# Transformer block with modulated rotary attention and a top-8 mixture of experts

A Trainium2 kernel in Tile, and a series of changes to it. Each change is traced through the code, then its result is given.

The kernel treats 16 batches of 512 tokens as 64 head groups of four heads. `attend` emits, for each head group, the score matmuls and exponentials of that group, the `late` weighted sums of the previous one and the row maxima of the one two ahead. Generators held by `Steps` emit preparation, `shift`, collection, projection, routing and placement in between, ordered by rank and by an estimate of engine time. Routed tokens are scattered into zeroed DRAM rows `xg`, taken in quads of four blocks through the expert matmuls into `yg`, then gathered and summed with a shared expert. Tile derives the semaphores from the accesses and grants slots per tag; `in_order` adds a chain on the Pool engine, and `need` forces steps out where a consumer is about to be emitted.

## The inputs

The reference program's inputs, by name, type and shape:

~~~text
L0_attn_x: float32 [16, 512, 128]
L0_attn_qkv_w: float32 [384, 128]
L0_attn_qkv_b: float32 [384]
L0_attn_proj_w: float32 [128, 128]
L0_attn_proj_b: float32 [128]
L0_ffn_router_w: float32 [160, 128]
L0_ffn_expert_bias: float32 [160]
L0_ffn_w_gate: float32 [160, 64, 128]
L0_ffn_w_down: float32 [160, 128, 64]
L0_ffn_w_gate_shared: float32 [64, 128]
L0_ffn_w_down_shared: float32 [128, 64]
L0_c: float32 [16, 128]
L0_wmod: float32 [128, 768]
~~~

## The kernel

This version passes the check below. Parts that the changes do not touch are left out, as marked.

~~~python
from contextlib import ExitStack
from collections import deque
from types import SimpleNamespace
import concourse.bass as bass
import concourse.tile as tile
from concourse import mybir
from concourse._compat import with_exitstack
FP = mybir.dt.float32
BF = mybir.dt.bfloat16
I32 = mybir.dt.int32
AF = mybir.ActivationFunctionType
ALU = mybir.AluOpType
AX = mybir.AxisListType
PSUM = bass.MemoryType.PSUM
SA, CA, GA, SB, CB, GB = range(6)
NB = 16
S = 512
D = 128
P = 128
NBLK = S // P
H = 16
HD = 8
HP = 32
GH = P // HP
NG = H // GH
NREP = 4
MROW = 96
VW = 168
E = 160
I = 64
NC = E * I // P
GROUPS = (7, 7, 2)
TOPK = 8
FAR = 1e30
TINY = 1e-30
LAG = 5
PACE, PACE_SLOTS = 1.55, 0.7
AFTER, LATER, AHEAD, SLACK = 0.8, 4.0, 3.0, 3.0
URGENT = 3
EPS = 1e-5
TOPK_EPS = 1e-9
ROUTED = 2.5
SCALE = HD ** -0.5
def slot_blocks(batches):
    return TOPK * NBLK * batches + NC
NKM = slot_blocks(max(GROUPS))
def heads_of(v):
    return v[:, :, 0 : H * (HD + 1)].rearrange("p n (h e) -> p n h e", e=HD + 1)
@with_exitstack
def block_kernel(ctx: ExitStack, tc: tile.TileContext, t: dict, out: bass.AP):
    nc = tc.nc
    PE, SP = mybir.EngineType.PE, mybir.EngineType.SP
# ... lines 53 to 55 left out
    const = ctx.enter_context(tc.tile_pool(name="const", bufs=1))
    sb = ctx.enter_context(tc.tile_pool(name="sb", bufs=1))
# ... lines 58 to 60 left out
    def load(name, shape, dt=FP, rows=False, pool=const):
        dst = pool.tile(shape, dt, tag=name, name=name)
        nc.sync.dma_start(out=dst, in_=t[name].partition_broadcast(P) if rows else t[name])
        return dst
    def mm(out_, lhsT, rhs, start=True, stop=True, share=1):
        steps.last = nc.tensor.matmul(out_, lhsT=lhsT, rhs=rhs, start=start, stop=stop).ins
        n = 1
        for d in rhs.shape[1:]:
            n *= d
        steps.work(max(n, 64) * (4 if rhs.dtype == FP else 1) / share / 2400)
    def turned(out_, in_, ident):
        steps.last = nc.tensor.transpose(out_, in_, ident).ins
        steps.work(0.11 if in_.dtype == FP else 0.06)
    xs = {}
    def fetch_x(b):
        xs[b] = sb.tile([P, NBLK, D], FP, tag="x", name="x", bufs=5)
        nc.sync.dma_start(out=xs[b], in_=t["x"][b].rearrange("(n p) d -> p n d", p=P))
    fetch_x(0)
    with tc.tile_pool(name="pmod", bufs=1, space=PSUM) as pp, tc.tile_pool(
        name="smod", bufs=1
    ) as sp:
# ... lines 82 to 85 left out
        gated = const.tile([D, NB], FP, tag="gated", name="gated")
        pb_ = pp.tile([D, 1], FP)
# ... lines 88 to 90 left out
        bias3 = const.tile([3, E], BF, tag="bias3", name="bias3")
        three_ = sp.tile([1, 3, E], BF)
# ... lines 93 to 99 left out
    sa = attn.enter_context(tc.tile_pool(name="attn", bufs=1))
    now.ps = attn.enter_context(tc.tile_pool(name="attn_ps", bufs=1, space=PSUM))
# ... lines 102 to 113 left out
    def load_rest():
        c.wrout = load("wroutT", [D, E])
        c.wgs = load("wgsT", [D, I])
        c.wds = load("wdsT", [I, D])
        c.bias_p = load("bias_p", [NC, 2])
        c.ones = load("ones", [P, 1])
        c.earlier = load("earlier", [P, P], BF)
        c.many = load("many", [1, P], BF)
        c.pairs = load("pairs", [NC, 2, NC])
        c.spread = load("spread", [NC, 2, E])
        c.table = load("table", [P, 2, NKM])
    eps = const.tile([P, 1], FP, tag="eps", name="eps")
    nc.vector.memset(eps, EPS)
    minus = const.tile([P, 1], FP, tag="minus", name="minus")
    nc.vector.memset(minus, -1.0)
    zeros = const.tile([P, 2, D], FP, tag="zeros", name="zeros")
    nc.vector.memset(zeros, 0.0)
    def bank2():
        return now.ps.tile([P, 2, S], FP, tag="s", name="s", bufs=now.pairs)
    def bank(shape=None, dt=FP):
        return now.ps.tile(shape or [P, S], dt, tag="o", name="o", bufs=1)
    stat = const.tile([P, 2, NB * NBLK, 2], FP, tag="stat", name="stat")
    def moments(kind, b, blocks):
        for j in blocks:
            six = sb.tile([P, 6], FP, tag="six", name="six", bufs=2)
            vec.bn_stats(six, xs[b][:, j, :])
            vec.bn_aggr(stat[:, kind, b * NBLK + j, :], six)
    def invert(kind, b):
        s = stat[:, kind, b * NBLK : (b + 1) * NBLK, 1]
        act.activation(s, s, AF.Ln, bias=eps)
        act.activation(s, s, AF.Exp, scale=-0.5)
    def offsets(kind, b):
        m = stat[:, kind, b * NBLK : (b + 1) * NBLK, 0]
        s = stat[:, kind, b * NBLK : (b + 1) * NBLK, 1]
        vec.scalar_tensor_tensor(m, m, -1.0, s, ALU.mult, ALU.mult)
    def normalize(y, kind, b):
        for j in range(NBLK):
            n = b * NBLK + j
            act.activation(
                y[:, j, :],
                xs[b][:, j, :],
                AF.Identity,
                bias=stat[:, kind, n, 0:1],
                scale=stat[:, kind, n, 1:2],
            )
    NO_SYNC = mybir.DependencyInfo(mybir.DependencyClass.NoSync, mybir.DependencyReason.DATA)
    SYNC = mybir.DependencyInfo(mybir.DependencyClass.Sync, mybir.DependencyReason.DATA)
    fence = const.tile([1, 8], FP, tag="fence", name="fence")
    behind = []
    def in_order(ins):
        if behind:
            tc.add_manual_dep(ins, behind[-1].name, NO_SYNC, reason="order of issue")
        behind.append(ins)
    def paced():
        mark = nc.gpsimd.memset(fence, 0.0).ins
        if steps.last is not None:
            tc.add_manual_dep(mark, steps.last.name, SYNC, reason="pace")
        in_order(mark)
    def side(op, *args):
        in_order(getattr(nc.gpsimd, op)(*args).ins)
        return LATER
    reps = []
    for i in range(NREP):
        pair = [
            sa.tile([P, GH, S], BF, tag=f"{side_}rep{i}", name=f"{side_}rep{i}") for side_ in "qk"
# ... lines 179 to 184 left out
    vs = [sa.tile([P, NBLK, VW], FP, tag=f"v{i}", name=f"v{i}") for i in range(3)]
# ... lines 186 to 190 left out
    def prepare(b):
# ... lines 192 to 198 left out
        xn = sa.tile([P, NBLK, D], FP, tag="xn", name="xn")
        normalize(xn, 0, b)
        yield
        pt = bank2()[:, 0, :]
        for j in range(NBLK):
            turned(pt[:, j * P : (j + 1) * P], xn[:, j, :], c.ident)
        hT = sa.tile([D, S], FP, tag="hT", name="hT")
        act.activation(
            hT, pt, AF.Identity, bias=mod[:, SA, b : b + 1], scale=mod[:, CA, b : b + 1]
        )
        for work in (rotate(b, 0, hT), rotate(b, 1, hT), values(b, hT)):
            steps.add(3, work, AFTER)
        yield
    def rotate(b, side_, hT):
        pq = bank2()
        rot = sa.tile([P, 2, S], FP, tag="rot", name="rot", bufs=2)
        for n in range(2):
            mm(pq[:, n, :], c.wqk[:, n, side_, :], hT)
        for n in range(2):
            vec.scalar_tensor_tensor(
                rot[:, n, :],
                pq[:, n, :],
                c.bqk[:, n, side_ : side_ + 1],
                c.turn[:, n, :],
                ALU.add,
                ALU.mult,
            )
        yield
        r = rot[:, 0, :]
        vec.tensor_tensor(r, r, rot[:, 1, :], ALU.add)
        three = sa.tile([P, 3, S], BF, tag="three", name="three", bufs=2)
        act.copy(three[:, 0, :], r)
        yield
        yield side("tensor_tensor", r, r, three[:, 0, :], ALU.subtract)
        act.copy(three[:, 1, :], r)
        yield
        yield side("tensor_tensor", three[:, 2, :], r, three[:, 1, :], ALU.subtract)
        to = parts[b % 3]
        for i in range(3):
            if side_ == 0:
                out_ = to[0].rearrange("g (d i) t -> (g d) i t", i=3)[:, i, :]
            else:
                out_ = to[1][:, HD * i : HD * (i + 1), :]
            nc.sync.dma_start(out=out_, in_=three[:, i, :])
        done[b] = done.get(b, 0) + 1
    def values(b, hT):
        pv = bank2()[:, 0, :].rearrange("p (j d) -> p j d", d=D)
        for j in range(NBLK):
            mm(pv[:, j, :], hT[:, j * P : (j + 1) * P], c.wv)
        act.copy(
            heads_of(vs[b % 3])[:, :, :, 0:HD], pv.rearrange("p j (h d) -> p j h d", d=HD)
        )
        done[b] = done.get(b, 0) + 1
        yield
    def fetch(gg):
        b, g = divmod(gg, NG)
        q, k = (rep[0 : 9 * HD].rearrange("r h t -> r (h t)") for rep in reps[gg % NREP])
        of = parts[b % 3]
        nc.sync.dma_start(out=k, in_=of[1, g].unsqueeze(1).broadcast_to([3 * HD, 3, GH * S]))
        for j in range(3):
            nc.sync.dma_start(out=q[3 * HD * j : 3 * HD * (j + 1)], in_=of[0, g])
    def scores(gg, heads, spans, keys):
        q, k = reps[gg % NREP]
        s = bank2().rearrange("p a t -> p (a t)").rearrange("p (h t) -> p h t", h=len(heads))
        n_bank = len(heads) // 2
        for a, h in enumerate(heads):
            for m, (i, c0) in enumerate(spans):
                first = m == 0 and a % n_bank == 0
                blk = slice(i * P, (i + 1) * P)
                if keys:
                    mm(s[:, a, c0 : c0 + S - P * i], k[:, h, blk], q[:, h, i * P : S], first, False)
                else:
                    n = P * (i + 1)
                    mm(
                        s[:, a, c0 : c0 + n], q[0:MROW, h, blk], k[0:MROW, h, 0:n], first, False
                    )
        mask = c.mask_k if keys else c.mask_q
        for a in range(2):
            if len(heads) == 4:
                c0 = 0 if keys else P
                mm(s[:, 2 * a : 2 * a + 2, c0 : c0 + P], c.identb, mask, False, True)
            elif len(spans) == 2:
                c0 = 0 if keys else 2 * P
                to = s[:, a, c0 : c0 + 2 * P].rearrange("p (n t) -> p n t", n=2)
                mm(to, c.identb, mask, False, True)
            else:
                c0 = 0 if keys else S - P
                mm(s[:, a, c0 : c0 + P], c.identb, mask[:, 0, :], False, True)
        return s
    mins = {}
    def maxima(gg, heads, spans):
        if gg not in mins:
            mins[gg] = sa.tile([P, NBLK, GH], FP, tag="mins", name="mins", bufs=3)
        s = scores(gg, heads, spans, False)
        for i, c0 in spans:
            vec.tensor_reduce(
                mins[gg][:, i, heads.start : heads.stop],
                s[:, :, c0 : c0 + P * (i + 1)],
                AX.X,
                ALU.max,
                negate=True,
            )
    MAXIMA = (
# ... lines 302 to 307 left out
    def shift(gg):
        m = mins.pop(gg)
        ms = sa.tile([P, NBLK, 3, GH], BF, tag="ms", name="ms", bufs=2)
        act.copy(ms[:, :, 0, :], m)
        yield
        vec.tensor_tensor(m, m, ms[:, :, 0, :], ALU.subtract)
        act.copy(ms[:, :, 1, :], m)
        yield
        vec.tensor_tensor(ms[:, :, 2, :], m, ms[:, :, 1, :], ALU.subtract)
        yield "o"
        pm = bank([3 * GH, S], BF)
        for j in range(NBLK):
            turned(pm[:, j * P : (j + 1) * P], ms[:, j].rearrange("p i h -> p (i h)"), c.identb)
        mT = sa.tile([3 * GH, S], BF, tag="mT", name="mT", bufs=2)
        act.copy(mT, pm)
        q = reps[gg % NREP][0]
        for i in range(3):
            nc.sync.dma_start(out=q[MROW + i : MROW + i + 1], in_=mT[GH * i : GH * (i + 1), :])
        shifted.add(gg)
    shifted = set()
    WEIGHTS = {0: (0, 0), 3: (1, 0), 1: (1, P), 2: (2, 0)}
    EXPS = (
# ... lines 330 to 335 left out
    pts = [
        sa.tile([P, GH, n], FP, tag=f"pT{i}", name=f"pT{i}") for i, n in enumerate((S, S, 2 * P))
    ]
    def exponentials(gg, heads, spans):
        s = scores(gg, heads, spans, True)
        pT = pts[WEIGHTS[spans[0][0]][0]]
        act.activation(pT[:, heads.start : heads.stop, :], s, AF.Exp, scale=SCALE)
    def weighted(gg, i, av):
        b, g = divmod(gg, NG)
        which, c0 = WEIGHTS[i]
        for r in range(GH):
            at = (GH * g + r) * (HD + 1)
            mm(
                av[HP * r : HP * (r + 1), i * P : S],
                vs[b % 3][:, i, at : at + HP],
                pts[which][:, r, c0 : c0 + S - P * i],
                i == 0,
                i == 2,
                share=GH,
            )
    def collect(g, avs, att):
# ... lines 357 to 360 left out
        rs = sb.tile([P, NBLK, GH], FP, tag="rs", name="rs")
        vec.reciprocal(rs, wide_[:, :, :, HD])
        n = HD * GH
        vec.tensor_tensor(
            att[:, :, g * n : (g + 1) * n].rearrange("p j (h d) -> p j h d", d=HD),
            wide_[:, :, :, 0:HD],
            rs.unsqueeze(3).broadcast_to([P, NBLK, GH, HD]),
            ALU.mult,
        )
    def project(b, att):
        pt = bank2()[:, 0, :]
        for j in range(NBLK):
            turned(pt[:, j * P : (j + 1) * P], att[:, j, :], c.ident)
        aT = sb.tile([D, S], FP, tag="gT", name="aT")
        act.copy(aT, pt)
        yield
        py = bank2()[:, 0, :]
        mm(py, c.wproj, aT)
        yT = sb.tile([D, S], FP, tag="gT", name="yT")
        act.activation(
            yT, py, AF.Identity, bias=gated[:, b : b + 1], scale=mod[:, GA, b : b + 1]
        )
        yield
        pt = bank2()[:, 0, :]
        for j in range(NBLK):
            turned(pt[:, j * P : (j + 1) * P], yT[:, j * P : (j + 1) * P], c.ident)
        vec.tensor_tensor(xs[b], xs[b], pt.rearrange("p (j d) -> p j d", d=D), ALU.add)
        nc.sync.dma_start(out=rest[b], in_=xs[b])
    rest = [tc.dram_tile([P, NBLK, D], FP, name=f"rest{b}") for b in range(NB)]
    rows = [tc.dram_tile([P, NBLK, D], FP, name=f"rows{b}") for b in range(NB)]
    class Group:
        def __init__(self, g):
            self.g, self.size, self.first = g, GROUPS[g], sum(GROUPS[:g])
            self.tb = NBLK * self.size
            self.nk = slot_blocks(self.size)
            self.nq = self.nk // 4
            self.scale = sb.tile([P, self.tb], FP, tag=f"scale{g}", name="scale")
            self.idx = sb.tile([P, self.tb, TOPK], I32, tag=f"idx{g}", name="idx")
            self.shift = sb.tile([P, self.nk, 2], FP, tag=f"shift{g}", name="shift")
            self.pid = sb.tile([1, self.nq, 9], I32, tag=f"pid{g}", name="pid")
            self.m, self.before = [], []
            self.xg = tc.dram_tile([self.nk * P, D], FP, name=f"xg{g}")
            self.yg = tc.dram_tile([self.nk * P, D], FP, name=f"yg{g}")
        def clear(self, k):
            view = self.xg.rearrange("(p n) d -> p n d", p=P)[:, k : k + 4, :]
            nc.sync.dma_start(
                out=view.rearrange("p (a n) d -> p a n d", a=2),
                in_=zeros.unsqueeze(1).broadcast_to([P, 2, 2, D]),
            )
    def route(gr, i):
        b = gr.first + i
        for j in range(0, NBLK, 2):
            moments(1, b, (j, j + 1))
            yield
        invert(1, b)
        pr = bank2()[:, 0, 0 : 2 * D].rearrange("p (n d) -> p n d", d=D)
        for n, kind in enumerate((SB, CB)):
            mm(pr[:, n, :], mod[:, kind, b : b + 1].broadcast_to([D, P]), c.ident)
        row = sb.tile([P, 2, D], FP, tag="row", name="row")
        act.copy(row, pr)
        yield
        offsets(1, b)
        yield
        h = sb.tile([P, NBLK, D], FP, tag="h", name="h")
        normalize(h, 1, b)
        xs.pop(b)
        yield
        full = [P, NBLK, D]
        side("tensor_tensor", h, h, row[:, 1:2, :].broadcast_to(full), ALU.mult)
        yield side("tensor_tensor", h, h, row[:, 0:1, :].broadcast_to(full), ALU.add) + 1.5
        nc.sync.dma_start(out=rows[b], in_=h)
        pt = bank2()[:, 0, :]
        for j in range(NBLK):
            turned(pt[:, j * P : (j + 1) * P], h[:, j, :], c.ident)
        hT = sb.tile([D, S], FP, tag="hT2", name="hT2")
        act.copy(hT, pt)
        yield
        pl = bank2()[:, :, 0 : 2 * E]
        for j in range(NBLK):
            to = pl[:, j // 2, j % 2 * E : (j % 2 + 1) * E]
            mm(to, hT[:, j * P : (j + 1) * P], c.wrout, j % 2 == 0, False)
            mm(to, c.onesb[0:3, :], bias3, False, j % 2 == 1)
        key = sb.tile([P, NBLK, E], FP, tag="prob", name="prob")
        act.activation(
            key.rearrange("p (a j) e -> p a (j e)", a=2), pl, AF.Exp, scale=-1.0
        )
        act.activation(key, key, AF.Identity, bias=minus, scale=-1.0)
        yield
        top = sb.tile([P, NBLK, TOPK], FP, tag="top", name="top")
        for j in range(NBLK):
            vec.max(top[:, j, :], key[:, j, :])
            vec.match_replace(
                out=key[:, j, :], in_to_replace=top[:, j, :], in_values=key[:, j, :], imm_value=1.0
            )
            if j % 2:
                yield
        m = sb.tile([P, NBLK, E], BF, tag="m", name="m", bufs=max(GROUPS) + 2)
        vec.tensor_scalar(m, key, 0.0, None, ALU.is_gt)
        gr.m.append(m)
        yield
        before = sb.tile([P, E], BF, tag="before", name="before", bufs=max(GROUPS) + 3)
        if i == 0:
            vec.memset(before, 0.0)
            gr.before.append(before)
            before = sb.tile([P, E], BF, tag="before", name="before", bufs=max(GROUPS) + 3)
        two = sb.tile([P, 2, E], BF, tag="two", name="two")
# ... lines 467 to 477 left out
    def place(gr):
        tmp = lambda shape, dt, tag: sb.tile(shape, dt, tag=tag, name=tag)
# ... lines 480 to 497 left out
        for a in range(2):
            mm(pe[:, a : a + 1], c.pairs[:, a, :], num[:, 2:3])
        edge = tmp([NC, 2], FP, "edge")
        vec.tensor_copy(edge, pe)
        vec.tensor_scalar(num[:, 3:4], edge[:, 0:1], float(P), None, ALU.mult)
# ... lines 503 to 505 left out
        pb = bank([1, E])
        for n, col in enumerate((3, 0)):
            mm(pb, num[:, col : col + 1], c.spread[:, n, :], n == 0, n == 1)
        first = tmp([1, 2, E], I32, "first")
        digits = tmp([1, 2, E], BF, "digits")
        vec.tensor_scalar(first[:, 0, :], pb, 1.0, None, ALU.add)
        vec.tensor_scalar(first[:, 1, :], first[:, 0, :], 255, None, ALU.bitwise_and)
        vec.tensor_scalar(first[:, 0, :], first[:, 0, :], 8, None, ALU.logical_shift_right)
        vec.tensor_copy(digits, first)
        yield "o"
        pair = tmp([NC, 2, NKM], FP, "of")
        ended, of = pair[:, 0, :nk], pair[:, 1, :nk]
        vec.tensor_scalar(ended, blocks[:NC, :], edge[:, 1:2], None, ALU.is_ge)
# ... lines 519 to 521 left out
        pp_ = bank([1, nk])
        mm(pp_, c.ones[:NC, :], ended)
        pid = gr.pid[:, : gr.nq, :]
        four = pp_.rearrange("o (q j) -> o q j", j=4)
        vec.tensor_scalar(pid[:, :, 1:5], four, float(NC - 1), None, ALU.min)
        vec.tensor_scalar(pid[:, :, 0:1], four[:, :, 0:1], float(NC - 4), None, ALU.min)
        vec.tensor_tensor(
            pid[:, :, 5:9],
            pid[:, :, 1:5],
            pid[:, :, 0:1].broadcast_to([1, gr.nq, 4]),
            ALU.subtract,
        )
        yield
        for i in range(gr.size):
            m = gr.m[i]
            eight = tmp([P, NBLK, TOPK], FP, "eight")
            key = tmp([P, NBLK, E], FP, "key")
            pk = bank2()[:, :, 0 : 2 * E]
            for j in range(NBLK):
                terms = [(c.onesb, gr.before[i]), (c.earlier, m[:, j, :])]
                terms += [(c.onesb, m[:, e, :]) for e in range(j)]
                terms += [(c.many, digits[:, 0, :]), (c.onesb[0:1, :], digits[:, 1, :])]
                for n, (w, r) in enumerate(terms):
                    to = pk[:, j // 2, j % 2 * E : (j % 2 + 1) * E]
                    mm(to, w, r, j % 2 == 0 and n == 0, j % 2 == 1 and n == len(terms) - 1)
            vec.tensor_tensor(
                key.rearrange("p (a j) e -> p a (j e)", a=2),
                pk,
                m.rearrange("p (a j) e -> p a (j e)", a=2),
# ... lines 551 to 553 left out
            for j in range(NBLK):
                vec.max(eight[:, j, :], key[:, j, :])
            yield
            at = gr.idx[:, NBLK * i : NBLK * (i + 1), :]
            low = tmp([P, 2, NBLK, TOPK], I32, "low")
            vec.tensor_scalar(at, eight, 1.0, None, ALU.subtract)
            vec.tensor_scalar(low[:, 0], at, P - 1, 2, ALU.bitwise_and, ALU.logical_shift_left)
            vec.tensor_scalar(low[:, 1], at, 7, 3, ALU.logical_shift_right, ALU.bitwise_and)
            vec.tensor_scalar(at, at, -4 * P, None, ALU.bitwise_and)
# ... lines 563 to 582 left out
    def look_ahead():
        if scatters:
            gr, i = scatters.popleft()
            h = sb.tile([P, NBLK, D], FP, tag="hs", name="hs", bufs=2)
            nc.sync.dma_start(out=h, in_=rows[gr.first + i])
            next_rows.append((gr, i, h))
# ... lines 589 to 613 left out
    class Quad:
        def __init__(self, gr, q):
            self.gr, self.q = gr, q
            self.rows = slice(4 * q * P, 4 * (q + 1) * P)
        def numbers(self, engine, at, n, top):
            return nc.values_load_multi_w_load_instructions(
                self.gr.pid[0:1, self.q, at : at + n],
                engines=[engine],
                min_val=0,
                max_val=top,
                skip_runtime_bounds_check_because="it counts pairs, and is clipped",
            )[1]
        def load(self):
            self.xs = moe.sb.tile([P, 4, D], FP, tag="xs", name="xs", bufs=4)
            nc.sync.dma_start(
                out=self.xs, in_=self.gr.xg[self.rows, :].rearrange("(p n) d -> p n d", n=4)
            )
            (p0,) = self.numbers(SP, 0, 1, NC - 4)
            self.wd = moe.sb.tile([P, 4, D], FP, tag="wd", name="wd", bufs=7)
            nc.sync.dma_start(out=self.wd, in_=t["wdT"][:, bass.ds(p0, 4), :])
        def turn(self):
            self.pids = self.numbers(PE, 1, 4, NC - 1)
            pt = now.ps.tile([P, S], FP, tag="turn", name="turn")
            for j in range(4):
                turned(pt[:, j * P : (j + 1) * P], self.xs[:, j, :], c.ident)
            self.xT = moe.sb.tile([P, S], FP, tag="xT", name="xT", bufs=2)
            act.copy(self.xT, pt)
        def up(self):
            self.pu = bank2().rearrange("p a (j n) -> p (a j) n", j=2)
            for j in range(4):
                mm(
                    self.pu[:, j, 0 : P + 2],
                    self.xT[:, j * P : (j + 1) * P],
                    wg[:, bass.ds(self.pids[j], 1), :].rearrange("p o n -> p (o n)"),
                )
            z = moe.sb.tile([P, 4, 2], FP, tag="z", name="z", bufs=2)
            self.zi = moe.sb.tile([P, 4, 2], FP, tag="zi", name="zi", bufs=3)
            zp = self.pu[:, :, P : P + 2]
            vec.tensor_tensor(z, zp, self.gr.shift[:, 4 * self.q : 4 * self.q + 4, :], ALU.add)
            vec.tensor_scalar(self.zi, z, 0.0, TINY, ALU.is_equal, ALU.mult)
            vec.tensor_tensor(zp, z, self.zi, ALU.add)
            vec.reciprocal(self.zi, zp)
            self.u = moe.sb.tile([P, 4, P + 2], FP, tag="su", name="su", bufs=3)
            act.activation(self.u, self.pu[:, :, 0 : P + 2], AF.Silu)
        def weigh(self):
            vec.tensor_tensor(self.zi, self.zi, self.u[:, :, P : P + 2], ALU.mult)
            hw = self.u[:, :, 0:P].rearrange("p n (a i) -> p n a i", a=2)
            vec.tensor_tensor(
                hw, hw, self.zi.unsqueeze(3).broadcast_to([P, 4, 2, I]), ALU.mult
            )
        def back(self):
            self.at = self.numbers(PE, 5, 4, 3)
            pt = now.ps.tile([P, S], FP, tag="back", name="back")
            for j in range(4):
                turned(pt[:, j * P : (j + 1) * P], self.u[:, j, 0:P], c.ident)
            self.hT = moe.sb.tile([P, S], FP, tag="hwT", name="hwT", bufs=2)
            act.copy(self.hT, pt)
        def down(self):
            py = now.ps.tile([P, S], FP, tag="down", name="down")
            for j in range(4):
                mm(
                    py[:, j * D : (j + 1) * D],
                    self.hT[:, j * P : (j + 1) * P],
                    self.wd[:, bass.ds(self.at[j], 1), :].rearrange("p o n -> p (o n)"),
                )
            y = moe.sb.tile([P, 4, D], FP, tag="y", name="y", bufs=3)
            nc.scalar.copy(y.rearrange("p n d -> p (n d)"), py)
            nc.sync.dma_start(
                out=self.gr.yg[self.rows, :].rearrange("(p n) d -> p n d", n=4), in_=y
            )
    residual = {}
    def shared_expert(b):
        xr = moe.sb.tile([P, NBLK, D], FP, tag="xr", name="xr", bufs=4)
        nc.sync.dma_start(out=xr, in_=rest[b])
        h = moe.sb.tile([P, NBLK, D], FP, tag="hr", name="hr")
        nc.sync.dma_start(out=h, in_=rows[b])
        yield "o"
        pg = bank([P, D])
        mm(pg, mod[:, GB, b : b + 1].broadcast_to([D, P]), c.ident)
        gate = moe.sb.tile([P, D], FP, tag="gate", name="gate", bufs=4)
        act.copy(gate, pg)
        yield "o"
        pt = bank()
        for j in range(NBLK):
            turned(pt[:, j * P : (j + 1) * P], h[:, j, :], c.ident)
        hT = moe.sb.tile([D, S], FP, tag="hrT", name="hrT")
        act.copy(hT, pt)
        wdg = moe.sb.tile([I, D], FP, tag="wdg", name="wdg")
        vec.tensor_tensor(wdg, c.wds, gate[0:I, :], ALU.mult)
        yield "o"
        ph = bank()[:I, :]
        mm(ph, c.wgs, hT)
        us = moe.sb.tile([I, S], FP, tag="us", name="us")
        act.activation(us, ph, AF.Silu)
        yield "o"
        py = bank([P, NBLK, D])
        for j in range(NBLK):
            mm(py[:, j, :], us[:, j * P : (j + 1) * P], wdg)
        vec.tensor_tensor(xr, xr, py, ALU.add)
        residual[b] = xr, gate
    gathers, sums = deque(), deque()
    def gathering():
        while True:
            while not gathers:
                yield None
            gr, i, j = gathers.popleft()
            got = moe.sb.tile([P, TOPK, D], FP, tag="got", name="got", bufs=LAG + 2)
            for k in range(TOPK):
# ... lines 722 to 733 left out
    def combine(gr, i, j, got):
        b = gr.first + i
        xr, gate = residual[b]
        for n in (4, 2, 1):
            vec.tensor_tensor(got[:, 0:n, :], got[:, 0:n, :], got[:, n : 2 * n, :], ALU.add)
        vec.scalar_tensor_tensor(
            got[:, 2, :],
            got[:, 0, :],
            gr.scale[:, NBLK * i + j : NBLK * i + j + 1],
            gate,
            ALU.mult,
            ALU.mult,
        )
        vec.tensor_tensor(xr[:, j, :], xr[:, j, :], got[:, 2, :], ALU.add)
        if j == NBLK - 1:
            nc.sync.dma_start(out=out[b].rearrange("(n p) d -> p n d", p=P), in_=xr)
    NGG = NB * NG
    groups = [Group(g) for g in range(len(GROUPS))]
    clears = deque((gr, k) for gr in groups for k in range(0, gr.nk, 4))
    wg = const.tile([D, NC, P + 2], FP, tag="wg", name="wg")
    placed, atts, collected = set(), {}, set()
    def stream(*sources):
        return next((s for s in map(next, sources) if s is not None), None)
    scatter = scattering()
    class Pacer:
        def __init__(self, pace, *sources):
            self.pace, self.sources, self.due = pace, sources, steps.now
        def __call__(self):
            while steps.now >= self.due:
                self.due = max(self.due, steps.now - 4 * self.pace) + self.pace
                if stream(*self.sources) is None:
                    break
    def collecting(gg, avs):
        b, g = divmod(gg, NG)
        if g == 0:
            atts[b] = sb.tile([P, NBLK, D], FP, tag="att", name="att")
        collect(g, avs, atts[b])
        collected.add(gg)
        if g == NG - 1:
            steps.add(2, projecting(b), AFTER)
        yield
    def projecting(b):
        yield from project(b, atts.pop(b))
        (gr,) = (gr for gr in groups if gr.first <= b < gr.first + gr.size)
        steps.add(4, routing(gr, b - gr.first), AFTER)
    def routing(gr, i):
        yield from route(gr, i)
        if i == gr.size - 1:
            steps.add(5, placing(gr), AFTER, "o")
    def placing(gr):
        while gr.g and gr.g - 1 not in placed:
            yield "o"
        yield from place(gr)
        placed.add(gr.g)
    def need(there):
        while not there():
            if not steps.tick():
                steps.skip()
    class Behind:
        gg = av = None
    behind_ = Behind()
    def late(i):
        gg, av = behind_.gg, behind_.av
        if gg is None:
            return
        weighted(gg, i, av)
        if i == 2:
            need(lambda: gg == 0 or gg - 1 in collected)
            avs = sb.tile([P, S], FP, tag="avs", name="avs")
            act.copy(avs, av)
            steps.add(1, collecting(gg, avs), steps.behind() + AFTER, "o")
    def attend(gg, pacer):
        def e(n):
            return lambda: exponentials(gg, *EXPS[n])
        def m(n):
            return lambda: gg + 2 < NGG and maxima(gg + 2, *MAXIMA[n])
        def w(i):
            return lambda: late(i)
        def first():
            behind_.gg, behind_.av = gg, now.ps.tile([P, S], FP, tag="av", name="av")
            weighted(gg, 0, behind_.av)
        order = (e(0), m(0), w(1), e(1), m(1), w(3), e(2), m(2), w(2), e(3), m(3), e(4), first, m(4))
        need(lambda: gg in shifted)
        for n, item in enumerate(order):
            item()
            if n % 5 == 2 and clears:
                gr, k = clears.popleft()
                gr.clear(k)
            steps.tick()
            pacer()
        if gg + NREP < NGG:
            need(lambda: done.get((gg + NREP) // NG) == 3)
            fetch(gg + NREP)
    nc.scalar.preload_act_table_set("natural_log_exp_and_others")
    fetch_x(1)
    fetch_x(2)
    load_rest()
    steps.add(3, prepare(0))
    need(lambda: done.get(0) == 3)
    fetch(0)
    fetch(1)
    steps.add(3, prepare(1))
    for gg in range(2):
        for heads, spans in MAXIMA:
            maxima(gg, heads, spans)
            steps.tick()
        if gg == 0:
            steps.add(0, shift(0))
            fetch(2)
            fetch(3)
    need(lambda: done.get(1) == 3)
    pacer = Pacer(PACE, scatter)
    for gg in range(NGG):
        b, g = divmod(gg, NG)
        if g == 0 and b + 2 < NB:
            steps.add(3, prepare(b + 2))
        if g == 2 and b + 3 < NB:
            need(lambda: b < 2 or b - 2 not in xs)
            fetch_x(b + 3)
        if gg + 1 < NGG:
            steps.add(0, shift(gg + 1), AFTER)
        attend(gg, pacer)
        k = (gg - 41) // 2
        if gg % 2 and 0 <= k < 8:
            sl = slice(k * NC // 8, (k + 1) * NC // 8)
            nc.sync.dma_start(out=wg[:, sl, :], in_=t["wgT"][:, sl, :])
    for i in (1, 3, 2):
        late(i)
        steps.tick()
    attn.close()
    moe.sb = ctx.enter_context(tc.tile_pool(name="moe", bufs=1))
    now.ps = ctx.enter_context(tc.tile_pool(name="moe_ps", bufs=1, space=PSUM))
    now.pairs = 2
    gather = gathering()
    pacer = Pacer(PACE_SLOTS, scatter, gather)
    quads = [Quad(gr, q) for gr in groups for q in range(gr.nq)]
    shares = deque((gr.first + i) for gr in groups for i in range(gr.size))
    shared_last, gathered_last = None, -1
    def prepare_sums():
        nonlocal shared_last, gathered_last
        if gathers:
            gathered_last = gathers[0][0].first + gathers[0][1]
        if shares and shares[0] <= gathered_last + 1 and (
            shared_last is None or shared_last in residual
        ):
            shared_last = shares.popleft()
            steps.add(1, shared_expert(shared_last))
    def add_up(most):
        while len(sums) > most:
            b = sums[0][0].first + sums[0][1]
            while b not in residual:
                prepare_sums()
                if not steps.tick():
                    steps.skip()
            combine(*sums.popleft())
    for i in range(-2, len(quads) + 5):
        for stage, q in (
            ("load", i + 2),
            ("turn", i),
            ("weigh", i - 2),
            ("up", i - 1),
            ("back", i - 3),
            ("down", i - 4),
        ):
            if not 0 <= q < len(quads):
                continue
            quad = quads[q]
            if stage == "load" and quad.q == 0:
                need(lambda: quad.gr.g in placed)
                while left[quad.gr.g]:
                    stream(scatter)
            getattr(quad, stage)()
# ... lines 906 to 917 left out
    def __init__(self, engine, steps, name):
        self.engine, self.steps, self.name = engine, steps, name
        self.rate, self.fixed = (960, 0.15) if name == "vec" else (1200, 0.22)
    def __getattr__(self, op):
        def call(*args, **kwargs):
            n = 1
            for a in (*args, *kwargs.values()):
                k = 1
                for d in getattr(a, "shape", ())[1:]:
                    k *= d
                n = max(n, k)
            us = n / self.rate * (6 if op == "reciprocal" else 1) + self.fixed
            self.steps.follow(self.name, us)
            return getattr(self.engine, op)(*args, **kwargs)
        return call
class Steps:
    def __init__(self):
        self.now = self.free = 0.0
        self.ends = {"vec": 0.0, "act": 0.0}
        self.all, self.last = [], None
    def work(self, us):
        self.now = max(self.now + us, *(e - AHEAD for e in self.ends.values()))
    def follow(self, name, us):
        self.ends[name] = max(self.ends[name], self.now + 0.3) + us
    def behind(self):
        return max(0.0, max(self.ends.values()) - self.now)
    def add(self, rank, steps, delay=0.0, kind=None):
        self.all.append([rank, self.now + delay, kind, steps])
        self.all.sort(key=lambda s: s[0])
    def tick(self, most=2):
        ran = 0
        for s in list(self.all):
            if ran == most:
                break
            if s[1] > self.now or (s[2] == "o" and self.free > self.now):
                continue
            if s[0] > URGENT and self.behind() > SLACK and self.now - s[1] < 2 * AHEAD:
                continue
            what = next(s[3], self)
            after = self.now + self.behind()
            if s[2] == "o":
                self.free = after + 0.3
            if what is self:
                self.all.remove(s)
            else:
                s[1] = after + (what if isinstance(what, float) else AFTER)
                s[2] = what if what == "o" else None
            ran += 1
        return ran
    def skip(self):
        self.now = max(
            self.now + 0.1, min(max(s[1], self.free if s[2] else 0.0) for s in self.all)
        )
def modulation(nc, t, const, pp, sp):
    cT = sp.tile([D, NB], FP, name="cT")
    wmod = sp.tile([D, 6 * D], FP, name="wmod")
    nc.sync.dma_start(out=cT, in_=t["cT"])
    nc.sync.dma_start(out=wmod, in_=t["wmod"])
    mod = const.tile([D, 6, NB], FP, tag="mod", name="mod")
    sc = sp.tile([D, NB], FP)
    nc.scalar.activation(sc, cT, AF.Silu)
    pm = pp.tile([D, 6, NB], FP)
# ... lines 980 to 986 left out
    for k in (GA, GB):
        g = mod[:, k, :]
        sign = sp.tile([D, NB], FP)
        nc.vector.tensor_scalar(sign, g, 0.0, 2.0, ALU.is_ge, ALU.mult)
        nc.vector.tensor_scalar(sign, sign, 1.0, None, ALU.subtract)
        mag = sp.tile([D, NB], FP)
# ... lines 993 to 997 left out
_OUT = (NB, S, D)
def _dims():
    import numpy as np
    return np.tile(np.repeat(np.arange(HD), GH), NG)
def _constants():
# ... lines 1003 to 1021 left out
    return {
# ... lines 1023 to 1033 left out
        "table": np.stack(
            [np.tile(block, (P, 1)), slot[:, None] + P * block[None, :]], 1
# ... lines 1036 to 1041 left out
def kernel(**inputs):
# ... lines 1043 to 1077 left out
    for name, v in arrays.items():
        v = np.ascontiguousarray(v)
        given[f"in_{name}"] = v
        aps[name] = nc.dram_tensor(
            f"in_{name}", v.shape, mybir.dt.from_np(v.dtype), kind="ExternalInput"
        ).ap()
    out = nc.dram_tensor("out", _OUT, FP, kind="ExternalOutput").ap()
# ... lines 1085 to 1089 left out
~~~

## The check

Each version is built for the chip and then run in the instruction-level simulator with its race detector on. The run must end, and the outputs must be finite and agree with the reference within bounds. A version can fail by a data race (a PSUM bank conflict among them), a semaphore race, a deadlock, NaN or inf, wrong values, a read of memory that it has not written, or a refusal by the build. The simulator fills memory that was never written with NaN and refuses most reads of bytes that still belong to an earlier tile. Tile gives a tile its slot at its first write; tiles of one tag take their slots in the order in which the code first writes them, while other ready work may be reordered; a deadlock over slots is found when the kernel is built.

## Change 1, to the kernel above

~~~diff
--- before.py
+++ after.py
@@ -29,12 +29,12 @@
 E = 160
 I = 64
 NC = E * I // P
-GROUPS = (7, 7, 2)
+GROUPS = (6, 5, 3, 2)
 TOPK = 8
 FAR = 1e30
 TINY = 1e-30
 LAG = 5
-PACE, PACE_SLOTS = 1.55, 0.7
+PACE, PACE_SLOTS = 1.3, 0.6
 AFTER, LATER, AHEAD, SLACK = 0.8, 4.0, 3.0, 3.0
 URGENT = 3
 EPS = 1e-5
@@ -308,11 +308,9 @@
     def shift(gg):
         m = mins.pop(gg)
         ms = sa.tile([P, NBLK, 3, GH], BF, tag="ms", name="ms", bufs=2)
-        act.copy(ms[:, :, 0, :], m)
-        yield
+        vec.tensor_copy(ms[:, :, 0, :], m)
         vec.tensor_tensor(m, m, ms[:, :, 0, :], ALU.subtract)
-        act.copy(ms[:, :, 1, :], m)
-        yield
+        vec.tensor_copy(ms[:, :, 1, :], m)
         vec.tensor_tensor(ms[:, :, 2, :], m, ms[:, :, 1, :], ALU.subtract)
         yield "o"
         pm = bank([3 * GH, S], BF)
@@ -320,9 +318,7 @@
             turned(pm[:, j * P : (j + 1) * P], ms[:, j].rearrange("p i h -> p (i h)"), c.identb)
         mT = sa.tile([3 * GH, S], BF, tag="mT", name="mT", bufs=2)
         act.copy(mT, pm)
-        q = reps[gg % NREP][0]
-        for i in range(3):
-            nc.sync.dma_start(out=q[MROW + i : MROW + i + 1], in_=mT[GH * i : GH * (i + 1), :])
+        nc.sync.dma_start(out=reps[gg % NREP][0][MROW : MROW + 3], in_=mT)
         shifted.add(gg)
     shifted = set()
     WEIGHTS = {0: (0, 0), 3: (1, 0), 1: (1, P), 2: (2, 0)}
@@ -629,7 +625,7 @@
                 out=self.xs, in_=self.gr.xg[self.rows, :].rearrange("(p n) d -> p n d", n=4)
             )
             (p0,) = self.numbers(SP, 0, 1, NC - 4)
-            self.wd = moe.sb.tile([P, 4, D], FP, tag="wd", name="wd", bufs=7)
+            self.wd = moe.sb.tile([P, 4, D], FP, tag="wd", name="wd", bufs=8)
             nc.sync.dma_start(out=self.wd, in_=t["wdT"][:, bass.ds(p0, 4), :])
         def turn(self):
             self.pids = self.numbers(PE, 1, 4, NC - 1)
@@ -807,15 +803,20 @@
             return lambda: exponentials(gg, *EXPS[n])
         def m(n):
             return lambda: gg + 2 < NGG and maxima(gg + 2, *MAXIMA[n])
+        def shift_next():
+            if gg + 2 < NGG:
+                steps.add(0, shift(gg + 2), steps.behind())
         def w(i):
             return lambda: late(i)
         def first():
             behind_.gg, behind_.av = gg, now.ps.tile([P, S], FP, tag="av", name="av")
             weighted(gg, 0, behind_.av)
-        order = (e(0), m(0), w(1), e(1), m(1), w(3), e(2), m(2), w(2), e(3), m(3), e(4), first, m(4))
+        order = (m(0), e(0), m(1), e(1), w(1), m(2), w(3), e(2), m(3), w(2), m(4), e(3), e(4), first)
         need(lambda: gg in shifted)
         for n, item in enumerate(order):
             item()
+            if n == 10:
+                shift_next()
             if n % 5 == 2 and clears:
                 gr, k = clears.popleft()
                 gr.clear(k)
@@ -837,8 +838,8 @@
         for heads, spans in MAXIMA:
             maxima(gg, heads, spans)
             steps.tick()
+        steps.add(0, shift(gg), steps.behind())
         if gg == 0:
-            steps.add(0, shift(0))
             fetch(2)
             fetch(3)
     need(lambda: done.get(1) == 3)
@@ -850,8 +851,6 @@
         if g == 2 and b + 3 < NB:
             need(lambda: b < 2 or b - 2 not in xs)
             fetch_x(b + 3)
-        if gg + 1 < NGG:
-            steps.add(0, shift(gg + 1), AFTER)
         attend(gg, pacer)
         k = (gg - 41) // 2
         if gg % 2 and 0 <= k < 8:
@@ -886,9 +885,9 @@
                 if not steps.tick():
                     steps.skip()
             combine(*sums.popleft())
-    for i in range(-2, len(quads) + 5):
+    for i in range(-3, len(quads) + 5):
         for stage, q in (
-            ("load", i + 2),
+            ("load", i + 3),
             ("turn", i),
             ("weigh", i - 2),
             ("up", i - 1),
~~~

The change splits routing into four groups, retunes pacing, moves `shift` to the vector engine with one DMA, queues it from a reordered `attend`, and loads quads three ahead. Two things are to be checked: whether the loads stay within the slots of `xs` and `wd`, and whether the `clears` issued in `attend` zero all of every group's `xg` before it is scattered into and read.

`load` of quad `i + 3` is the first stage of an iteration, and `turn` reads quad `i` later in the same one. Quads `i` to `i + 3` hold `xs` tiles, four for `bufs=4`; the new one takes the slot of quad `i - 1`, transposed an iteration earlier. `down` reads `wd` of quad `i - 4`, so eight tiles are live for `bufs=8`. The loads fit.

`slot_blocks` gives 272, 240, 176 and 144 blocks, 832 in all, and `clears` has one entry per four: 208. `if n % 5 == 2 and clears:` holds for n = 2, 7 and 12, so 64 calls of `attend` pop 192.

The 16 entries left are the last of group 3: columns 80 to 143 of its `p n d` view, 8192 rows. Scatters of two batches fill 2 · 512 · 8 = 8192 of its 18432 rows, placed by routing, and 10240 are zeroed. Every row that is both zeroed and scattered leaves one that is neither. `load` reads all 36 quads, padding included, and so reads NaN.

Verdict: it produces NaN or inf.

Result: the version produced NaN or inf.

~~~text
NonfiniteError: xg3_251 has 5632 nan elements, 8.59375%
~~~

## Change 2, to the kernel above

~~~diff
--- before.py
+++ after.py
@@ -320,9 +320,7 @@
             turned(pm[:, j * P : (j + 1) * P], ms[:, j].rearrange("p i h -> p (i h)"), c.identb)
         mT = sa.tile([3 * GH, S], BF, tag="mT", name="mT", bufs=2)
         act.copy(mT, pm)
-        q = reps[gg % NREP][0]
-        for i in range(3):
-            nc.sync.dma_start(out=q[MROW + i : MROW + i + 1], in_=mT[GH * i : GH * (i + 1), :])
+        nc.sync.dma_start(out=reps[gg % NREP][0][MROW : MROW + 3], in_=mT)
         shifted.add(gg)
     shifted = set()
     WEIGHTS = {0: (0, 0), 3: (1, 0), 1: (1, P), 2: (2, 0)}
~~~

The change replaces the three per-term DMAs at the end of `shift` with one DMA from all of `mT` into three rows of `reps`. Two things are to be checked: whether row `GH * i + h` of `mT` lands in row `MROW + i` at head `h`, and whether that write is ordered before the `scores` of `exponentials` that read those rows.

`ms[:, j].rearrange("p i h -> p (i h)")` puts term i of head h in column `GH * i + h`, and the transposes make that a row of `mT`, 12 rows of 512 tokens. The destination is three partitions of 4 · 512 contiguous values, so both sides hold 6144 elements. Walked in order, source rows 4i to 4i + 3 fill the 2048 values of partition `MROW + i`, row 4i + h at head h. The Trainium skill's "DMA: Bandwidth & Descriptors" takes an SBUF side's partition from dim 0 alone; the later dims here stay inside a row.

The DMA is emitted before `shifted.add(gg)`, and `attend` runs `need(lambda: gg in shifted)` before its first item. `exponentials` calls `scores` with `keys` true, which reads `q[:, h, i * P : S]`, all rows, so it depends on the write. Of `q`, `maxima` reads only `q[0:MROW, h, blk]`, and `fetch` writes rows 0 to 71. The earlier reader of rows 96 to 98 in this buffer, `exponentials` of `gg - 4`, was emitted before `shift(gg)` is queued.

Verdict: it passes the check.

Result: the version passed the check.

## Change 3, on top of change 2

~~~diff
--- before.py
+++ after.py
@@ -29,12 +29,12 @@
 E = 160
 I = 64
 NC = E * I // P
-GROUPS = (7, 7, 2)
+GROUPS = (6, 5, 3, 2)
 TOPK = 8
 FAR = 1e30
 TINY = 1e-30
 LAG = 5
-PACE, PACE_SLOTS = 1.55, 0.7
+PACE, PACE_SLOTS = 1.3, 0.6
 AFTER, LATER, AHEAD, SLACK = 0.8, 4.0, 3.0, 3.0
 URGENT = 3
 EPS = 1e-5
@@ -308,11 +308,9 @@
     def shift(gg):
         m = mins.pop(gg)
         ms = sa.tile([P, NBLK, 3, GH], BF, tag="ms", name="ms", bufs=2)
-        act.copy(ms[:, :, 0, :], m)
-        yield
+        vec.tensor_copy(ms[:, :, 0, :], m)
         vec.tensor_tensor(m, m, ms[:, :, 0, :], ALU.subtract)
-        act.copy(ms[:, :, 1, :], m)
-        yield
+        vec.tensor_copy(ms[:, :, 1, :], m)
         vec.tensor_tensor(ms[:, :, 2, :], m, ms[:, :, 1, :], ALU.subtract)
         yield "o"
         pm = bank([3 * GH, S], BF)
@@ -627,7 +625,7 @@
                 out=self.xs, in_=self.gr.xg[self.rows, :].rearrange("(p n) d -> p n d", n=4)
             )
             (p0,) = self.numbers(SP, 0, 1, NC - 4)
-            self.wd = moe.sb.tile([P, 4, D], FP, tag="wd", name="wd", bufs=7)
+            self.wd = moe.sb.tile([P, 4, D], FP, tag="wd", name="wd", bufs=8)
             nc.sync.dma_start(out=self.wd, in_=t["wdT"][:, bass.ds(p0, 4), :])
         def turn(self):
             self.pids = self.numbers(PE, 1, 4, NC - 1)
@@ -805,16 +803,21 @@
             return lambda: exponentials(gg, *EXPS[n])
         def m(n):
             return lambda: gg + 2 < NGG and maxima(gg + 2, *MAXIMA[n])
+        def shift_next():
+            if gg + 2 < NGG:
+                steps.add(0, shift(gg + 2), steps.behind())
         def w(i):
             return lambda: late(i)
         def first():
             behind_.gg, behind_.av = gg, now.ps.tile([P, S], FP, tag="av", name="av")
             weighted(gg, 0, behind_.av)
-        order = (e(0), m(0), w(1), e(1), m(1), w(3), e(2), m(2), w(2), e(3), m(3), e(4), first, m(4))
+        order = (m(0), e(0), m(1), e(1), w(1), m(2), w(3), e(2), m(3), w(2), m(4), e(3), e(4), first)
         need(lambda: gg in shifted)
         for n, item in enumerate(order):
             item()
-            if n % 5 == 2 and clears:
+            if n == 10:
+                shift_next()
+            if n % 4 == 1 and clears:
                 gr, k = clears.popleft()
                 gr.clear(k)
             steps.tick()
@@ -835,8 +838,8 @@
         for heads, spans in MAXIMA:
             maxima(gg, heads, spans)
             steps.tick()
+        steps.add(0, shift(gg), steps.behind())
         if gg == 0:
-            steps.add(0, shift(0))
             fetch(2)
             fetch(3)
     need(lambda: done.get(1) == 3)
@@ -848,8 +851,6 @@
         if g == 2 and b + 3 < NB:
             need(lambda: b < 2 or b - 2 not in xs)
             fetch_x(b + 3)
-        if gg + 1 < NGG:
-            steps.add(0, shift(gg + 1), AFTER)
         attend(gg, pacer)
         k = (gg - 41) // 2
         if gg % 2 and 0 <= k < 8:
@@ -884,9 +885,9 @@
                 if not steps.tick():
                     steps.skip()
             combine(*sums.popleft())
-    for i in range(-2, len(quads) + 5):
+    for i in range(-3, len(quads) + 5):
         for stage, q in (
-            ("load", i + 2),
+            ("load", i + 3),
             ("turn", i),
             ("weigh", i - 2),
             ("up", i - 1),
~~~

The change uses four groups, retunes pacing, does `shift` on the vector engine, queues it inside a reordered `attend`, clears more often, and loads quads three ahead. Two things are to be checked: whether `clears` covers each group's `xg` before that group's scatters, and whether each `exponentials` overwrites a `pts` buffer only after `late` has emitted the previous head group's reads of it.

The four groups have 272, 240, 176 and 144 blocks, so `clears` holds 68 + 60 + 44 + 36 = 208 entries. `if n % 4 == 1 and clears:` holds for n = 1, 5, 9 and 13, four per `attend`, 256 over 64 calls. The groups are finished after 17, 32, 43 and 52 calls. `placing` is queued only after the route of a group's last batch, which needs head groups 23, 43, 55 and 63 collected. Every clear is emitted before the rows to scatter are known.

`late(1)` and `late(3)` read `pts[1]`, and `late(2)` reads `pts[2]`. In the version it starts from, `e(0)` and `e(1)` already precede `w(3)` and `w(2)`, so they write `pts[0]`; `e(2)` precedes `w(2)`, so it spares `pts[2]`.

Now `w(1)` and `w(3)` stand at n = 4 and 6, `e(2)` at 7, `w(2)` at 9, `e(3)` and `e(4)` at 11 and 12. `first` reads `pts[0]` at 13, ahead of the next `e(0)`. `m(4)` at n = 10 also precedes `shift_next`, so `mins` is whole when popped.

Verdict: it passes the check.

Result: the version passed the check.

## Change 4, on top of change 3

~~~diff
--- before.py
+++ after.py
@@ -811,7 +811,7 @@
         def first():
             behind_.gg, behind_.av = gg, now.ps.tile([P, S], FP, tag="av", name="av")
             weighted(gg, 0, behind_.av)
-        order = (m(0), e(0), m(1), e(1), w(1), m(2), w(3), e(2), m(3), w(2), m(4), e(3), e(4), first)
+        order = (e(0), m(0), w(1), e(1), m(1), w(3), e(2), m(2), w(2), e(3), m(3), e(4), first, m(4))
         need(lambda: gg in shifted)
         for n, item in enumerate(order):
             item()
~~~

The change reorders the items of `attend`, putting `e(0)` first and `m(4)` last, and leaves `shift_next` at `n == 10`. Two things are to be checked: whether each `late` reads its `pts` buffer before `exponentials` overwrites it, and whether all five `maxima` for `gg + 2` have written `mins` before `shift(gg + 2)` pops and reads it.

In the new order `w(1)` is item 2, `w(3)` item 5, `e(2)` item 6, `w(2)` item 8, `e(3)` item 9 and `e(4)` item 11. The version it starts from has `e(0)` and `e(1)` before all three `late` calls, so they write only `pts[0]`, and `e(2)` before `w(2)`, so it spares `pts[2]`. Each `late` therefore reads its buffer before it is overwritten.

Item 10 is now `m(3)`, and `shift_next` queues `shift(gg + 2)` right after it, while `m(4)` is item 13. The generator is due at `now + steps.behind()`. The matmuls of `e(4)` and `first`, and those of steps run by the ticks after items 10 to 12, advance `now`; in head groups where they cover the backlog, `m = mins.pop(gg)` comes before `m(4)`.

`vec.tensor_copy(ms[:, :, 0, :], m)` then reads all 16 columns, and the columns of `m(4)` were never written in that tile. `m(4)` finds `gg not in mins` and opens another. With `bufs=3`, the unwritten bytes still belong to an earlier `mins` tile, and the read is refused; a chip would use what that tile left there.

Verdict: it reads memory that it has not written, or goes out of bounds.

Result: the version read memory that it had not written, or went out of bounds.

~~~text
RuntimeError: Attempt to read data for sbuf tensor mins_2440 (id: 229) accessed memory that's potentially conflicting with
  - mins_1999 (line 291, id: 200)
~~~

## Change 5, to the kernel above

~~~diff
--- before.py
+++ after.py
@@ -691,20 +691,20 @@
         pg = bank([P, D])
         mm(pg, mod[:, GB, b : b + 1].broadcast_to([D, P]), c.ident)
         gate = moe.sb.tile([P, D], FP, tag="gate", name="gate", bufs=4)
-        act.copy(gate, pg)
+        nc.scalar.copy(gate, pg)
         yield "o"
         pt = bank()
         for j in range(NBLK):
             turned(pt[:, j * P : (j + 1) * P], h[:, j, :], c.ident)
         hT = moe.sb.tile([D, S], FP, tag="hrT", name="hrT")
-        act.copy(hT, pt)
+        nc.scalar.copy(hT, pt)
         wdg = moe.sb.tile([I, D], FP, tag="wdg", name="wdg")
         vec.tensor_tensor(wdg, c.wds, gate[0:I, :], ALU.mult)
         yield "o"
         ph = bank()[:I, :]
         mm(ph, c.wgs, hT)
         us = moe.sb.tile([I, S], FP, tag="us", name="us")
-        act.activation(us, ph, AF.Silu)
+        nc.scalar.activation(us, ph, AF.Silu)
         yield "o"
         py = bank([P, NBLK, D])
         for j in range(NBLK):
@@ -760,7 +760,7 @@
             self.pace, self.sources, self.due = pace, sources, steps.now
         def __call__(self):
             while steps.now >= self.due:
-                self.due = max(self.due, steps.now - 4 * self.pace) + self.pace
+                self.due = max(self.due, steps.now - 2 * self.pace) + self.pace
                 if stream(*self.sources) is None:
                     break
     def collecting(gg, avs):
@@ -800,8 +800,8 @@
         if i == 2:
             need(lambda: gg == 0 or gg - 1 in collected)
             avs = sb.tile([P, S], FP, tag="avs", name="avs")
-            act.copy(avs, av)
-            steps.add(1, collecting(gg, avs), steps.behind() + AFTER, "o")
+            nc.scalar.copy(avs, av)
+            steps.add(1, collecting(gg, avs), 1.5, "o")
     def attend(gg, pacer):
         def e(n):
             return lambda: exponentials(gg, *EXPS[n])
~~~

The change takes several scalar operations in `shared_expert` and `late` out of the `act` estimate, halves the `Pacer` backlog, and fixes the delay of `collecting` at 1.5. Two things are to be checked: whether `collecting` emits its reads of `avs` before the next head group's copy takes that slot, and whether scatters and gathers are still emitted before the stages that consume them.

`late(2)` runs `need(lambda: gg == 0 or gg - 1 in collected)` before it makes `avs` and copies into it. `collecting` executes `collected.add(gg)` only after `collect(g, avs, atts[b])` has returned, so all reads of the old tile are emitted before the first write of the new one. The single `avs` slot passes on by a wait that points backwards. The 1.5 sets only the first due time; if nothing is due, `steps.skip()` advances `now`, so `need` ends.

`steps.now - 2 * self.pace` bounds how many calls of `stream` one `pacer()` makes up for. It decides no consumer. Before a group's first `load`, `while left[quad.gr.g]:` runs `stream(scatter)` until that group's scatters are out. `combine` takes its `got` from `sums.popleft()` under `len(sums) > most`, so a later gather makes a later sum, and `add_up` first turns `tick` until `b` is in `residual`.

`prepare_sums` still asks for `shared_last in residual`, so one `shared_expert` at a time uses `hr`, `hrT`, `wdg` and `us`, whatever its estimate.

Verdict: it passes the check.

Result: the version passed the check.

## Change 6, on top of change 5

~~~diff
--- before.py
+++ after.py
@@ -691,7 +691,7 @@
         pg = bank([P, D])
         mm(pg, mod[:, GB, b : b + 1].broadcast_to([D, P]), c.ident)
         gate = moe.sb.tile([P, D], FP, tag="gate", name="gate", bufs=4)
-        nc.scalar.copy(gate, pg)
+        act.copy(gate, pg)
         yield "o"
         pt = bank()
         for j in range(NBLK):
@@ -851,7 +851,7 @@
             need(lambda: b < 2 or b - 2 not in xs)
             fetch_x(b + 3)
         if gg + 1 < NGG:
-            steps.add(0, shift(gg + 1), AFTER)
+            steps.add(0, shift(gg + 1), 2.5)
         attend(gg, pacer)
         k = (gg - 41) // 2
         if gg % 2 and 0 <= k < 8:
@@ -868,23 +868,13 @@
     pacer = Pacer(PACE_SLOTS, scatter, gather)
     quads = [Quad(gr, q) for gr in groups for q in range(gr.nq)]
     shares = deque((gr.first + i) for gr in groups for i in range(gr.size))
-    shared_last, gathered_last = None, -1
     def prepare_sums():
-        nonlocal shared_last, gathered_last
-        if gathers:
-            gathered_last = gathers[0][0].first + gathers[0][1]
-        if shares and shares[0] <= gathered_last + 1 and (
-            shared_last is None or shared_last in residual
-        ):
-            shared_last = shares.popleft()
-            steps.add(1, shared_expert(shared_last))
+        if gathers and shares and shares[0] <= gathers[0][0].first + gathers[0][1] + 1:
+            steps.add(1, shared_expert(shares.popleft()))
     def add_up(most):
         while len(sums) > most:
             b = sums[0][0].first + sums[0][1]
-            while b not in residual:
-                prepare_sums()
-                if not steps.tick():
-                    steps.skip()
+            need(lambda: b in residual)
             combine(*sums.popleft())
     for i in range(-2, len(quads) + 5):
         for stage, q in (
~~~

The change returns the `gate` copy to `act`, delays `shift` by 2.5, and removes the `shared_last` and `gathered_last` bookkeeping from `prepare_sums` and `add_up`. Two things are to be checked: whether a `shared_expert` is already queued for every `b` that `need` awaits in `residual`, and whether `shared_expert` generators can share the single slots of `hr`, `hrT`, `wdg`, `us` and bank `o` without a cyclic wait.

`prepare_sums` pops from `shares` while `gathers` is non-empty and `shares[0]` is at most one past the batch at its head. With batch b there, its four blocks one after another, it queues the experts of b and b + 1. `need(lambda: b in residual)` then waits on a queued generator, which `tick` and `skip` move on.

No test now holds b + 1 back until b is in `residual`. Call the two generators A and B. After an "o" step of A, `tick` sets `self.free = after + 0.3`, while A is due again at `after + AFTER`, 0.8; B comes due first, and they alternate. A's third step fills `hrT` and `wdg`, B's third step transposes into bank `o`, and A's fourth step follows.

B's `nc.scalar.copy(hT, pt)` needs the one `hrT` slot, held until A's `mm(ph, c.wgs, hT)`. That matmul needs the one `o` bank, held by B's `pt` until B's copy reads it. B's `wdg` waits too, for A's fifth step, which lies beyond. Each waits on the other, and neither can be issued.

Verdict: it deadlocks.

Result: the version deadlocked.

~~~text
DeadlockException: Deadlock detected!
Tile o_27069 (needed by I-27070, InstMatmult from kernel.py::66) is waiting for a slot of tag 'o' (without tag= or offset=, a tile's tag is its name) of pool 'moe_ps' (bufs=1); all of that tag's slots are held by o_27060.
Tile hrT_27065 (needed by I-27066, InstTensorCopy from kernel.py::700) is waiting for a slot of tag 'hrT' (without tag= or offset=, a tile's tag is its name) of pool 'moe' (bufs=1); all of that tag's slots are held by hrT_27056.
Tile wdg_27067 (needed by I-27068, InstTensorTensor from kernel.py::921) is waiting for a slot of tag 'wdg' (without tag= or offset=, a tile's tag is its name) of pool 'moe' (bufs=1); all of that tag's slots are held by wdg_27058.
If the tiles on a line above must be live at the same time, raise bufs= for their tag or give some of them another tag.
[cut]
~~~

## Change 7, to the kernel above

~~~diff
--- before.py
+++ after.py
@@ -439,12 +439,12 @@
         for j in range(NBLK):
             to = pl[:, j // 2, j % 2 * E : (j % 2 + 1) * E]
             mm(to, hT[:, j * P : (j + 1) * P], c.wrout, j % 2 == 0, False)
-            mm(to, c.onesb[0:3, :], bias3, False, j % 2 == 1)
+            mm(to, c.onesb[0:3, :], bias3, False, True)
         key = sb.tile([P, NBLK, E], FP, tag="prob", name="prob")
-        act.activation(
+        nc.scalar.activation(
             key.rearrange("p (a j) e -> p a (j e)", a=2), pl, AF.Exp, scale=-1.0
         )
-        act.activation(key, key, AF.Identity, bias=minus, scale=-1.0)
+        nc.scalar.activation(key, key, AF.Identity, bias=minus, scale=-1.0)
         yield
         top = sb.tile([P, NBLK, TOPK], FP, tag="top", name="top")
         for j in range(NBLK):
@@ -506,12 +506,12 @@
         pb = bank([1, E])
         for n, col in enumerate((3, 0)):
             mm(pb, num[:, col : col + 1], c.spread[:, n, :], n == 0, n == 1)
-        first = tmp([1, 2, E], I32, "first")
+        first = tmp([1, 3, E], I32, "first")
         digits = tmp([1, 2, E], BF, "digits")
         vec.tensor_scalar(first[:, 0, :], pb, 1.0, None, ALU.add)
-        vec.tensor_scalar(first[:, 1, :], first[:, 0, :], 255, None, ALU.bitwise_and)
-        vec.tensor_scalar(first[:, 0, :], first[:, 0, :], 8, None, ALU.logical_shift_right)
-        vec.tensor_copy(digits, first)
+        vec.tensor_scalar(first[:, 1, :], first[:, 0, :], 8, None, ALU.logical_shift_right)
+        vec.tensor_scalar(first[:, 2, :], first[:, 0, :], 255, None, ALU.bitwise_and)
+        vec.tensor_copy(digits, first[:, 1:3, :])
         yield "o"
         pair = tmp([NC, 2, NKM], FP, "of")
         ended, of = pair[:, 0, :nk], pair[:, 1, :nk]
@@ -535,7 +535,7 @@
         for i in range(gr.size):
             m = gr.m[i]
             eight = tmp([P, NBLK, TOPK], FP, "eight")
-            key = tmp([P, NBLK, E], FP, "key")
+            key = tmp([P, NBLK, E], FP, "prob")
             pk = bank2()[:, :, 0 : 2 * E]
             for j in range(NBLK):
                 terms = [(c.onesb, gr.before[i]), (c.earlier, m[:, j, :])]
@@ -543,7 +543,7 @@
                 terms += [(c.many, digits[:, 0, :]), (c.onesb[0:1, :], digits[:, 1, :])]
                 for n, (w, r) in enumerate(terms):
                     to = pk[:, j // 2, j % 2 * E : (j % 2 + 1) * E]
-                    mm(to, w, r, j % 2 == 0 and n == 0, j % 2 == 1 and n == len(terms) - 1)
+                    mm(to, w, r, j % 2 == 0 and n == 0, n == len(terms) - 1)
             vec.tensor_tensor(
                 key.rearrange("p (a j) e -> p a (j e)", a=2),
                 pk,
@@ -637,7 +637,7 @@
             for j in range(4):
                 turned(pt[:, j * P : (j + 1) * P], self.xs[:, j, :], c.ident)
             self.xT = moe.sb.tile([P, S], FP, tag="xT", name="xT", bufs=2)
-            act.copy(self.xT, pt)
+            nc.scalar.copy(self.xT, pt)
         def up(self):
             self.pu = bank2().rearrange("p a (j n) -> p (a j) n", j=2)
             for j in range(4):
@@ -654,7 +654,7 @@
             vec.tensor_tensor(zp, z, self.zi, ALU.add)
             vec.reciprocal(self.zi, zp)
             self.u = moe.sb.tile([P, 4, P + 2], FP, tag="su", name="su", bufs=3)
-            act.activation(self.u, self.pu[:, :, 0 : P + 2], AF.Silu)
+            nc.scalar.activation(self.u, self.pu[:, :, 0 : P + 2], AF.Silu)
         def weigh(self):
             vec.tensor_tensor(self.zi, self.zi, self.u[:, :, P : P + 2], ALU.mult)
             hw = self.u[:, :, 0:P].rearrange("p n (a i) -> p n a i", a=2)
@@ -667,7 +667,7 @@
             for j in range(4):
                 turned(pt[:, j * P : (j + 1) * P], self.u[:, j, 0:P], c.ident)
             self.hT = moe.sb.tile([P, S], FP, tag="hwT", name="hwT", bufs=2)
-            act.copy(self.hT, pt)
+            nc.scalar.copy(self.hT, pt)
         def down(self):
             py = now.ps.tile([P, S], FP, tag="down", name="down")
             for j in range(4):
~~~

The change sets more stop flags on matmuls, separates the digit integers in `first`, moves `key` in `place` to tag `prob`, and bypasses the `act` estimate in several places. Two things are to be checked: whether matmuls after an earlier stop in the same bank still produce the intended sums, and whether `place` and `route` can share the one `prob` slot while their steps interleave.

In `pl` the matmul with `j % 2 == 0` starts the bank's group, and its bias matmul now stops it, before the odd `j` enters the same bank with `start` false. By the Trainium skill's "PSUM — Partial Sum Buffer" the stop flag does nothing on silicon and the even `j` has cleared the whole bank's bits, so a chip's sums stand.

Tag `prob` has one slot. `route` writes `key` there and still uses it across three yields, down to `vec.tensor_scalar(m, key, 0.0, None, ALU.is_gt)`. `place` of group 0 runs beside the routes of group 1, and its `tensor_tensor` into `key` is emitted inside that window.

That instruction waits for the slot. The `vec.max`, `match_replace` and `is_gt` that free it come after it on VectorE, whose instructions `manual_schedule` keeps in the order written. Its `pk` keeps one of the `s` pairs; `maxima` pairs emitted later wait for reductions queued behind it, and once the remaining pairs are held, the next score matmul finds none. Nothing moves.

Verdict: it deadlocks.

Result: the version deadlocked.

~~~text
DeadlockException: Deadlock detected!
Tile prob_7263 (needed by I-7287, InstTensorTensor from kernel.py::931) is waiting for a slot of tag 'prob' (without tag= or offset=, a tile's tag is its name) of pool 'sb' (bufs=1); all of that tag's slots are held by prob_7107.
Tile s_7319 (needed by I-7320, InstMatmult from kernel.py::66) is waiting for a slot of tag 's' (without tag= or offset=, a tile's tag is its name) of pool 'attn_ps' (bufs=3); all of that tag's slots are held by s_7264, s_7296, s_7308.
If the tiles on a line above must be live at the same time, raise bufs= for their tag or give some of them another tag.
  line 1085, in kernel: with tile.TileContext(nc) as tc:
~~~
